# A change to a kernel

A Trainium2 kernel in raw Bass. Each change is traced through the code before it is run; then its result is given, and at the end why.

## The inputs

From the reference program:

~~~python
kernel_name = 'mk_adaln_attn_ffn_d1_seqx_r2_f6b2fd'
~~~

The reference program's inputs, by name, type and shape:

~~~text
x: float32 [8, 512, 512]
itok_B_0_30: int32 [8]
condB_zX: float32 [8]
condB_zY: float32 [8]
condB_zR: float32 [8]
L0_cond_weights: float32 [32, 512, 512]
L0_attn_time_maa_k: float32 [1, 1, 512]
L0_attn_time_maa_v: float32 [1, 1, 512]
L0_attn_time_maa_r: float32 [1, 1, 512]
L0_attn_time_maa_g: float32 [1, 1, 512]
L0_attn_time_decay: float32 [16, 1]
L0_attn_time_faaaa: float32 [16, 1]
L0_attn_Wr: float32 [512, 512]
L0_attn_Wk: float32 [512, 512]
L0_attn_Wv: float32 [512, 512]
L0_attn_Wg: float32 [512, 512]
L0_attn_Wo: float32 [512, 512]
L0_attn_ln_w: float32 [512]
L0_attn_ln_b: float32 [512]
L0_ffn_Wr: float32 [512, 8]
L0_ffn_br: float32 [8]
L0_ffn_W1: float32 [8, 512, 512]
L0_ffn_b1: float32 [8, 512]
L0_ffn_W2: float32 [8, 512, 512]
L0_ffn_b2: float32 [8, 512]
~~~

## The kernel

This version passes the check below. Parts that the changes do not touch are left out, as marked.

~~~python
from contextlib import ExitStack
import numpy as np
import concourse.bass as bass
from concourse import mybir
F32 = mybir.dt.float32
F32R = mybir.dt.float32r
I32 = mybir.dt.int32
ACT = mybir.ActivationFunctionType
ALU = mybir.AluOpType
AX = mybir.AxisListType
P = 128
B, T, D = 8, 512, 512
KT = D // P
H, N = 16, 32
G = P // N
E = 8
CAP = B * T // E
EW = D + 4
META_GATE, META_TOKEN = D, D + 1
TRASH_ROWS = 2 * CAP
GN_EPS = 1e-5 * 64
HUGE_RATE = 1e30
PV_, PK_, PR_, PG_ = range(4)
RING = 4
C_ID, C_TRI, C_BLK, C_LAG, C_GT, C_Q = (128 * i for i in range(6))
C_TAIL = 6 * 128
C_PRI = C_TAIL + 1
C_EOFF = C_PRI + E
C_TOK = C_EOFF + E
C_TRASH = C_TOK + KT
CW = C_TRASH + 2 * KT
# ... lines 32 to 43 left out
    def __init__(self, reg, off):
        self.reg, self.off = reg, off
    def __sub__(self, k):
        return Step(self.reg, self.off - k)
    def __add__(self, k):
        return Step(self.reg, self.off + k)
    def at(self, per, k):
        return self.reg * per + (self.off * per + k)
    def exists(self):
        return not isinstance(self.reg, int) or 0 <= self.reg + self.off < B
    def index(self):
        return self.reg + self.off
def wait(eng, sem, value):
    if isinstance(value, int) and value <= 0:
        return
    eng.wait_ge(sem, value)
def build(nc, x, subj, zxyr, wcond, maa, wproj, wo, decay_heads, decay_rows, bonus, ln_wb, router_w,
          router_b, w1, b1, w2, b2, consts, out):
    slots = nc.dram_tensor("slots", (2 * B * T, EW), F32).ap()
    ctx, attention_memory, experts_memory = ExitStack(), ExitStack(), ExitStack()
    with ctx:
        def sb(name, shape, dt=F32):
            return ctx.enter_context(nc.sbuf_tensor(name, shape, dt))
        def sb_a(name, shape, dt=F32):
            return attention_memory.enter_context(nc.sbuf_tensor(name, shape, dt))
        def sb_e(name, shape, dt=F32):
            return experts_memory.enter_context(nc.sbuf_tensor(name, shape, dt))
        def sem(name):
            return ctx.enter_context(nc.semaphore(name))
# ... lines 73 to 102 left out
        with ExitStack() as overlaid:
            xw = overlaid.enter_context(nc.sbuf_tensor("xw", [P, 2, KT, T], F32))
        mix_hi = sb_a("mix_hi", [P, RING, T], F32R)
        mix_lo = sb_a("mix_lo", [P, RING, T], F32R)
        hs = sb_a("hs", [P, KT, T + 1])
        kr = sb_a("kr", [P, 2, KT, T])
# ... lines 109 to 111 left out
        rbd = sb_a("rbd", [P, KT, G, P])
# ... lines 113 to 117 left out
        mixed = (kdec, st_old)
# ... lines 119 to 142 left out
        bank = [ctx.enter_context(nc.psum_tensor(f"bank{i}", [P, 512], F32)) for i in range(8)]
        LOW, HIGH = bank[:4], bank[4:]
# ... lines 145 to 150 left out
        s_xw = sem("s_xw")
        s_wp = [sem(f"s_wp{i}") for i in range(5)]
# ... lines 153 to 166 left out
        s_sc = sem("s_sc")
# ... lines 168 to 170 left out
        s_pv = sem("s_pv")
# ... lines 172 to 174 left out
        s_pev = sem("s_pev")
        s_hev = sem("s_hev")
# ... lines 177 to 182 left out
        s_diff = sem("s_diff")
        s_mixed = sem("s_mixed")
        s_mix = sem("s_mix")
# ... lines 186 to 188 left out
        s_st = sem("s_st")
# ... lines 190 to 193 left out
        NR = 31
# ... lines 195 to 197 left out
        s_rbd = sem("s_rbd")
# ... lines 199 to 218 left out
        N_ZERO = 16 * (E + 2)
        N_TAB = 2 + 2 * H + 3
        n_cst, n_cst2 = 6 * 16, 5 * 16
        def used_wait(eng, b, p, tt):
            if tt < KT - 1:
                wait(eng, s_used, b.at(12, 3 * p + tt + 1))
            else:
                wait(eng, s_proj, b.at(16, 4 * p + 4))
        def after_attention(eng, b):
            if b.exists():
                eng.wait_ge(s_pv, b.at(16, 16))
        def attention_bodies(eng, body):
            for b in range(2):
                body(Step(0, b))
            with eng.Fori(0, B - 3) as i:
                body(Step(i, 2))
            for b in range(B - 1, B + 2):
                body(Step(0, b))
        def load_weights(sp, t, e):
            n = t.index() * 2 + e
            sp.dma_start(w_raw[:, e, 0, :, :],
                         w1[bass.ds(n, 1)].rearrange("a (k p) f -> p (a k) f", p=P)).then_inc(s_we[e], 16)
            sp.dma_start(w_raw[:, e, 1, :, :],
                         w2[bass.ds(n, 1)].rearrange("a (k p) f -> p (a k) f", p=P)).then_inc(s_we[e], 16)
        def load_rows(sp, t, e):
            n = t.index() * 2 + e
            sp.dma_start(rows_sb[:, e, :],
                         slots[bass.ds(n * CAP, CAP)].rearrange("(p r) c -> p (r c)", r=KT)).then_inc(s_ein[e], 16)
            sp.dma_start(b2_sb[:, e, :], b2[bass.ds(n, 1)].to_broadcast([P, D])).then_inc(s_ein[e], 16)
        @block.sync
        def _(sp):
            sp.dma_start(subj_sb[:], subj).then_inc(s_subj, 16)
            sp.dma_start(cst[:], consts).then_inc(s_cst, 16)
            sp.dma_start(rate_h[:, 1, :], decay_heads.to_broadcast([P, H])).then_inc(s_cst, 16)
            sp.dma_start(rate_p[:, 1, :], decay_rows).then_inc(s_cst, 16)
            sp.dma_start(bonus_sb[:], bonus.to_broadcast([P, H])).then_inc(s_cst, 16)
            sp.dma_start(maa_sb[:], maa).then_inc(s_cst, 16)
            sp.dma_start(zs[:], zxyr.to_broadcast([P, 3, B])).then_inc(s_cst, 16)
            sp.wait_ge(s_subj, 16)
            def load_xw(b):
                s = sp.value_load(subj_sb[0:1, bass.ds(b.index(), 1)], min_val=0, max_val=wcond.shape[0] - 1)
                xs = x[bass.ds(b.index(), 1)].rearrange("a (p r) t -> (a p) r t", r=KT)
                ws = wcond[bass.ds(s, 1)].rearrange("a (p r) t -> (a p) r t", r=KT)
                for r in range(KT):
                    if (b - 1).exists():
                        used_wait(sp, b - 1, PG_, r)
                    sp.dma_start(xw[:, 0, r, :], xs[:, r, :]).then_inc(s_xw, 16)
                    sp.dma_start(xw[:, 1, r, :], ws[:, r, :]).then_inc(s_xw, 16)
            load_xw(Step(0, 0))
            sp.dma_start(lnwb[:], ln_wb).then_inc(s_cst2, 16)
            sp.dma_start(rw_sb[:], router_w.rearrange("(k p) e -> p k e", p=P)).then_inc(s_cst2, 16)
            sp.dma_start(rb_sb[:], router_b.to_broadcast([P, E])).then_inc(s_cst2, 16)
            sp.dma_start(b1_sb[:], b1).then_inc(s_cst2, 16)
            sp.dma_start(trash[:], consts[:, C_TOK:C_TOK + KT]).then_inc(s_cst2, 16)
            for p in range(5):
                src = wproj[p] if p < 4 else wo
                dst = p_raw[p] if p < 4 else wo_sb[:]
                sp.dma_start(dst, src.rearrange("(k p) o -> p k o", p=P)).then_inc(s_wp[p], 16)
            sp.wait_ge(s_plo, PR_ + 1)
            def body(b):
                if (b - 1).exists():
                    wait(sp, s_lap, (b - 2).at(20, 20))
                    wait(sp, s_lv, (b - 2).at(4, 4))
                    wait(sp, s_lq, (b - 2).at(4, 4))
                    wait(sp, s_store, (b - 2).at(16, 16))
                    sp.dma_start(x1h[:, 1:KT + 1, :],
                                 x[bass.ds((b - 1).index(), 1)].rearrange("a (p r) t -> (a p) r t", r=KT)
                                 ).then_inc(s_resid, 16)
                    sp.wait_ge(s_x1, (b - 1).at(4, 4))
                    sp.dma_start(out[bass.ds((b - 1).index() * T, T)].rearrange("(p r) t -> p r t", r=KT),
                                 x1h[:, 1:KT + 1, :]).then_inc(s_store, 16)
                    for lo, hi in ((1, 113), (113, P)):
                        sp.dma_start(x1h[lo:hi, 0, :], x1h[lo - 1:hi - 1, KT, :]).then_inc(s_halo, 16)
                    for lo, hi in ((0, 112), (112, P - 1)):
                        sp.dma_start(x1h[lo:hi, KT + 1, :], x1h[lo + 1:hi + 1, 1, :]).then_inc(s_halo, 16)
                    sp.dma_start(x1h[0:1, 0, :], x1h[0:1, 2, :]).then_inc(s_halo, 16)
                    sp.dma_start(x1h[P - 1:P, KT + 1, :], x1h[P - 1:P, KT - 1, :]).then_inc(s_halo, 16)
                if b.exists() and (b + 1).exists():
                    load_xw(b + 1)
# ... lines 298 to 321 left out
        def _(pe):
            def split_product(dst, lhs_hi, lhs_lo, rhs_hi, rhs_lo, start, stop):
                pe.matmul(dst, lhs_hi, rhs_hi, start=start, stop=False)
                pe.matmul(dst, lhs_hi, rhs_lo, start=False, stop=False)
                return pe.matmul(dst, lhs_lo, rhs_hi, start=False, stop=stop)
            def cond_tile(b, m, dst):
                if m == 0:
                    pe.wait_ge(s_xw, b.at(128, 128))
                for r in range(KT):
                    last = pe.matmul(dst[:], xw[:, 0, r, m * P:(m + 1) * P], xw[:, 1, r, :], start=r == 0, stop=r == KT - 1)
                last.then_inc(s_cond, 1)
            def project(b, p, banks, free):
                pe.wait_ge(s_plo, p + 1)
                for tt in range(KT):
                    pe.wait_ge(s_mix, b.at(16, 4 * p + tt + 1))
                    j = (4 * p + tt) % RING
                    for m in range(KT):
                        if tt == 0:
                            free(m)
                        ms = slice(m * P, (m + 1) * P)
                        if p == PV_:
                            operands = (mix_hi[:, j, ms], mix_lo[:, j, ms], p_hi[:, p, tt, :], p_lo[:, p, tt, :])
                        else:
                            operands = (p_hi[:, p, tt, ms], p_lo[:, p, tt, ms], mix_hi[:, j, :], mix_lo[:, j, :])
                        ins = split_product(banks[m][:], *operands, tt == 0, tt == KT - 1)
                        if tt == KT - 1:
                            ins.then_inc(s_proj, 1)
                    if tt < KT - 1:
                        ins.then_inc(s_used, 1)
            def output_product(b):
                pe.wait_ge(s_wp[4], 16)
                pe.wait_ge(s_z, b.at(4, 4))
                for r in range(KT):
                    nxt = b + 1
                    if nxt.exists():
                        pe.wait_ge(s_pev, nxt.at(16, 4 * PR_ + r + 1))
                    else:
                        wait(pe, s_sd, b.at(4, 4))
                        wait(pe, s_st, b.at(5, 5))
                    for k in range(KT):
                        last = pe.matmul(LOW[r][:], zt[:, k, r * P:(r + 1) * P], wo_sb[:, k, :],
                                         start=k == 0, stop=k == KT - 1)
                    last.then_inc(s_o, 1)
# ... lines 365 to 389 left out
            def prefix(b):
                pe.wait_ge(s_rt, b.at(NR, 8))
                if (b + 1).exists():
                    pe.wait_ge(s_x1, (b + 1).at(4, 2))
                pe.matmul(LOW[1][:, 0:E], tri, cnt[:], start=True, stop=False, skip_group_check=True)
                pe.matmul(LOW[1][:, E:2 * E], ones[:], cnt[:], start=False, stop=True,
                          skip_group_check=True).then_inc(s_pre, 1)
# ... lines 397 to 409 left out
            def bank_of_state(b, c):
                if c > 0:
                    wait(pe, s_st, b.at(5, (1, 2)[c - 1]))
                elif (b - 1).exists():
                    pe.wait_ge(s_x1, (b - 1).at(4, 3))
                else:
                    pe.wait_ge(s_pev, b.at(16, 4 * PR_ + 3))
            def k_transpose(b, c):
                bank_of_state(b, c)
                for g in range(KT):
                    last = pe.transpose(LOW[2][:, g * P:(g + 1) * P], kr[:, 0, g, c * P:(c + 1) * P], ident)
                last.then_inc(s_ktr, 1)
            def state_product(b, c):
                pe.wait_ge(s_kdec, b.at(3, c + 1))
                for g in range(KT):
                    last = pe.matmul(LOW[2][:, g * P:(g + 1) * P], kdec[:, g * P:(g + 1) * P],
                                     v_sb[:, c, g * P:(g + 1) * P], start=True, stop=True)
                last.then_inc(s_kv, 1)
            def bank_of_y(b, c):
                if c >= 2:
                    pe.wait_ge(s_sd, b.at(4, c - 1))
                elif (b - 2).exists():
                    pe.wait_ge(s_rt, (b - 2).at(NR, 1 if c == 0 else 12))
                elif (b - 1).exists():
                    pe.wait_ge(s_x1, (b - 1).at(4, c + 1))
                else:
                    pe.wait_ge(s_pev, b.at(16, 4 * PR_ + c + 1))
            def from_state(b, c):
                bank_of_y(b, c)
                pe.wait_ge(s_st, b.at(5, (1, 3, 5)[c - 1]))
                pe.wait_ge(s_rdec, b.at(3, c))
                for g in range(KT):
                    last = pe.matmul(LOW[c % 2][:, g * P:(g + 1) * P], state[:, c % 2, g, :], rdec[:, c % 2, g, :],
                                     start=g == 0, stop=False, skip_group_check=True)
                last.then_inc(s_inter, 1)
            def from_scores(b, c):
                if c == 0:
                    bank_of_y(b, 0)
                for g in range(KT):
                    pe.wait_ge(s_mask, b.at(16, 4 * c + g + 1))
                    for i in range(G):
                        h0 = g * P + i * N
                        last = pe.matmul(LOW[c % 2][i * N:(i + 1) * N, g * P:(g + 1) * P], v_sb[:, c, h0:h0 + N],
                                         att[:, g, i * P:(i + 1) * P], start=c == 0 and g == 0,
                                         stop=g == KT - 1, skip_group_check=True)
                    last.then_inc(s_pv, 1)
            def variance(b, c):
                pe.wait_ge(s_sq, b.at(8, 2 * c + 2))
                pe.matmul(LOW[c % 2][:], blk_mean[:], sq[:], start=True, stop=True).then_inc(s_var, 1)
            def cond_bank(b, m):
                if m > 0:
                    pe.wait_ge(s_hev, (b + 1).at(4, m))
                elif (b - 1).exists():
                    pe.wait_ge(s_x1, (b - 1).at(4, 4))
                else:
                    pe.wait_ge(s_pev, b.at(16, 4 * PR_ + 4))
            def body(b):
                if b.exists():
                    def free_v(m):
                        wait(pe, s_mask, b.at(16, 0))
                    def free_k(m):
                        if not (b - 1).exists():
                            if m == 0:
                                pe.wait_ge(s_hev, 4)
                        elif m < 2:
                            pe.wait_ge(s_sd, (b - 1).at(4, m + 3))
                        elif m == 2:
                            pe.wait_ge(s_st, (b - 1).at(5, 5))
                        else:
                            pe.wait_ge(s_hev, b.at(4, 4))
                    def free_r(m):
                        pe.wait_ge(s_pev, b.at(16, 4 * PK_ + m + 1))
                    def free_g(m):
                        pe.wait_ge(s_pev, b.at(16, m + 1))
                    project(b, PV_, HIGH, free_v)
                if (b - 1).exists():
                    variance(b - 1, KT - 1)
                if b.exists():
                    project(b, PK_, LOW, free_k)
                    project(b, PR_, LOW, free_r)
                if (b - 1).exists():
                    output_product(b - 1)
                if b.exists():
                    project(b, PG_, HIGH, free_g)
                if (b - 2).exists():
                    logits(b - 2)
                if not b.exists():
                    if (b - 2).exists():
                        prefix(b - 2)
                    return
                for c in range(KT):
                    if c == KT - 1 and (b + 1).exists():
                        cond_bank(b, c)
                        cond_tile(b + 1, c, LOW[3])
                    scores(b, c)
                    if c < KT - 1:
                        k_transpose(b, c)
                    if c > 0:
                        from_scores(b, c - 1)
                    elif (b - 2).exists():
                        prefix(b - 2)
                    if c < KT - 1 and (b + 1).exists():
                        cond_bank(b, c)
                        cond_tile(b + 1, c, LOW[3])
                    if c > 0:
                        variance(b, c - 1)
                    if c < KT - 1:
                        state_product(b, c)
                    if c > 0:
                        from_state(b, c)
                from_scores(b, KT - 1)
            for m in range(KT):
                if m == 0:
                    pe.wait_ge(s_cst, n_cst)
                    pe.wait_ge(s_init, 2)
                cond_tile(Step(0, 0), m, LOW[m])
            attention_bodies(pe, body)
            def e_transpose(t, e, first):
                pe.wait_ge(s_ein[e], t.at(32, 32))
                rows = rows_sb[:, e, :].rearrange("p (r c) -> p r c", r=KT)
                for k in range(KT):
                    if not first:
                        pe.wait_ge(s_relu, t.at(16, 8 * (e - 1) + 2 * k + 2))
                    for r in range(KT):
                        last = pe.transpose(LOW[k][:, r * P:(r + 1) * P], rows[:, r, k * P:(k + 1) * P], ident)
                    last.then_inc(s_etr, 1)
            def e_up(t, e):
                pe.wait_ge(s_wlo, t.at(4, 2 * e + 1))
                pe.wait_ge(s_xlo, t.at(8, 4 * e + 4))
                for k in range(KT):
                    for m in range(KT):
                        ins = split_product(LOW[m][:], w_hi[:, e, 0, k, m * P:(m + 1) * P],
                                            w_lo[:, e, 0, k, m * P:(m + 1) * P], xt_hi[:, k, :], xt_lo[:, k, :],
                                            k == 0, k == KT - 1)
                        if k == KT - 1:
                            ins.then_inc(s_up, 1)
# ... lines 546 to 576 left out
        def _(act):
# ... lines 578 to 589 left out
            def h_evac(b, m, src):
                if m == 0:
                    wait(act, s_mix, (b - 1).at(16, 16))
                act.wait_ge(s_cond, b.at(4, m + 1))
                act.activation(hs[:, m, 1:T + 1], src[:], ACT.Copy).then_inc(s_hev, 1)
            def w_high(t, e, w):
                if w == 0:
                    act.wait_ge(s_we[e], t.at(32, 32))
                act.activation(w_hi[:, e, w, :, :], w_raw[:, e, w, :, :], ACT.Copy).then_inc(s_whi, 1)
            def mix_high(b, t):
                j = t - RING
                if t == 0:
                    act.wait_ge(s_cond, b.at(4, 4))
                used_wait(act, b if j >= 0 else b - 1, (j % 16) // 4, j % 4)
                act.wait_ge(s_mixed, b.at(16, t + 1))
                act.activation(mix_hi[:, t % RING, :], mixed[t % 2][:], ACT.Copy).then_inc(s_mhi, 1)
            def p_high(p):
                if p == PV_:
                    act.wait_ge(s_wv, 3)
                else:
                    act.wait_ge(s_wp[p], 16)
                act.activation(p_hi[:, p, :, :], p_raw[p], ACT.Copy).then_inc(s_phi, 1)
# ... lines 612 to 619 left out
            def proj_evac(b, p, banks):
                for m in range(KT):
                    act.wait_ge(s_proj, b.at(16, 4 * p + m + 1))
                    if m == 0:
                        if p == PV_:
                            wait(act, s_pv, b.at(16, 0))
                        if p == PR_:
                            wait(act, s_rbd, b.at(16, 0))
                            act.wait_ge(s_plo, PG_ + 1)
                        if p == PG_:
                            wait(act, s_o, b.at(4, 0))
                    if p == PG_:
                        act.activation(zt[:, m, :].rearrange("p (r q) -> p r q", r=KT),
                                       banks[m][:].rearrange("p (q r) -> p r q", r=KT), ACT.Gelu).then_inc(s_pev, 1)
                    else:
                        o = v_sb[:, m, :] if p == PV_ else kr[:, p - PK_, m, :]
                        act.activation(o, banks[m][:], ACT.Copy).then_inc(s_pev, 1)
            def lap_factor(b, r):
                if r == 0:
                    act.wait_ge(s_x1, b.at(4, 4))
                    after_attention(act, b + 1)
                if r >= 2:
                    act.wait_ge(s_lap, b.at(20, 5 * (r - 2) + 5))
                act.sem_inc(s_act_on, 1)
                act.wait_ge(s_tab, N_TAB)
                act.activation(lq[:, r % 2, :], x1h[:, r + 1, :], ACT.Identity, bias=zq[:, 1, bass.ds(b.index(), 1)],
                               scale=zq[:, 0, bass.ds(b.index(), 1)]).then_inc(s_lq, 1)
            def du_evac(b):
                for k in range(KT):
                    act.wait_ge(s_dtr, b.at(4, k + 1))
                    if k >= 2:
                        act.wait_ge(s_log, b.at(4, k - 1))
                    act.activation(dut[:, k % 2, :], HIGH[k][:], ACT.Copy).then_inc(s_dev, 1)
            def body(b):
                now, before, last = b.exists(), (b - 1).exists(), (b - 2).exists()
                if last:
                    lap_factor(b - 2, 0)
                    lap_factor(b - 2, 1)
                if now:
                    mix_high(b, 4)
                    mix_high(b, 5)
                    proj_evac(b, PV_, HIGH)
                if before:
                    deviation(b - 1, KT - 1)
                if not now and before:
                    act.wait_ge(s_pv, 16 * B)
                    for e in range(2):
                        for w in range(2):
                            w_high(Step(0, 0), e, w)
                if now:
                    mix_high(b, 6)
                if before:
                    affine(b - 1, KT - 1)
                if now:
                    mix_high(b, 7)
                if last:
                    lap_factor(b - 2, 2)
                if now:
                    mix_high(b, 8)
                    proj_evac(b, PK_, LOW)
                    mix_high(b, 9)
                if last:
                    lap_factor(b - 2, 3)
                if now:
                    mix_high(b, 10)
                    mix_high(b, 11)
                    proj_evac(b, PR_, LOW)
                    for t in range(12, 16):
                        mix_high(b, t)
                    proj_evac(b, PG_, HIGH)
                if (b - 2).exists():
                    du_evac(b - 2)
                    act.wait_ge(s_rt, (b - 2).at(NR, 3))
                    act.activation(lg[:, 2, :, :], lg[:, 1, :, :], ACT.Exp).then_inc(s_rex, 1)
                if b.exists():
                    for c in range(KT):
                        if c == KT - 1 and (b + 1).exists():
                            h_evac(b + 1, c, LOW[3])
                            mix_high(b + 1, 0)
                        if c > 0:
                            squares(b, c - 1)
                        if c < KT - 1 and (b + 1).exists():
                            h_evac(b + 1, c, LOW[3])
                        if c == KT - 1 and (b + 1).exists():
                            mix_high(b + 1, 1)
                        if c > 0:
                            deviation(b, c - 1)
                            affine(b, c - 1)
                    if (b + 1).exists():
                        mix_high(b + 1, 2)
                        mix_high(b + 1, 3)
                    squares(b, KT - 1)
            def squares(b, c):
                act.wait_ge(s_pv, b.at(16, 4 * c + 4))
                if c >= 2:
                    act.wait_ge(s_z, b.at(4, c - 1))
                else:
                    wait(act, s_z, b.at(4, c - 2 + 1))
                act.activation(yc[:, c % 2, :], LOW[c % 2][:], ACT.Copy).then_inc(s_sq, 1)
                wait(act, s_nrm, b.at(8, 2 * c))
                act.activation(sq[:], LOW[c % 2][:], ACT.Square).then_inc(s_sq, 1)
            def deviation(b, c):
                act.wait_ge(s_var, b.at(4, c + 1))
                act.activation(sq[:], LOW[c % 2][:], ACT.Sqrt, bias=eps[:]).then_inc(s_sd, 1)
            def affine(b, c):
                act.wait_ge(s_nrm, b.at(8, 2 * c + 2))
                for g in range(KT):
                    y = yc[:, c % 2, g * P:(g + 1) * P]
                    act.activation(y, y, ACT.Identity, bias=lnwb[:, 1, g:g + 1], scale=lnwb[:, 0, g:g + 1]).then_inc(s_aff, 1)
            attention_bodies(act, body)
            def e_evac(t, e):
                for k in range(KT):
                    act.wait_ge(s_etr, t.at(8, 4 * e + k + 1))
                    act.activation(xt_hi[:, k, :], LOW[k][:], ACT.Copy).then_inc(s_xhi, 1)
# ... lines 734 to 762 left out
        def _(dve):
# ... lines 764 to 782 left out
            n_tab = N_TAB - 3
            dve.tensor_scalar(zq[:, 0, :], zs[:, 2, :], -1.0, None, ALU.mult).then_inc(s_tab, 1)
            dve.tensor_tensor(zq[:, 1, :], zs[:, 0, :], zs[:, 1, :], ALU.add).then_inc(s_tab, 1)
            dve.wait_ge(s_tab, n_tab + 2)
            dve.scalar_tensor_tensor(zq[:, 1, :], zq[:, 1, :], -2.0, zs[:, 2, :], ALU.mult, ALU.add).then_inc(s_tab, 1)
            def mixed_tile(b, t):
                p, tt = t // 4, t % 4
                m = mixed[t % 2][:]
                if p == PV_:
                    dve.wait_ge(s_hev, b.at(4, tt + 1))
                dve.tensor_tensor(m, hs[:, tt, 0:T], hs[:, tt, 1:T + 1], ALU.subtract).then_inc(s_diff, 1)
                dve.wait_ge(s_diff, b.at(16, t + 1))
                dve.scalar_tensor_tensor(m, m, maa_sb[:, p, tt:tt + 1], hs[:, tt, 1:T + 1],
                                         ALU.mult, ALU.add).then_inc(s_mixed, 1)
            def mixed_low(b, t):
                dve.wait_ge(s_mhi, b.at(16, t + 1))
                dve.tensor_tensor(mix_lo[:, t % RING, :], mixed[t % 2][:], mix_hi[:, t % RING, :].bitcast(F32),
                                  ALU.subtract).then_inc(s_mix, 1)
            def p_low(p):
                dve.wait_ge(s_phi, p + 1)
                dve.tensor_tensor(p_lo[:, p, :, :], p_raw[p], p_hi[:, p, :, :].bitcast(F32),
                                  ALU.subtract).then_inc(s_plo, 1)
            def laplacian(b, r):
                y = x1h[:, r + 1, :]
                s = b.index()
                lhr, lvr, lqr = lh[:, r % 2, :], lv[:, r % 2, :], lq[:, r % 2, :]
                if r == 0:
                    after_attention(dve, b + 1)
                dve.tensor_tensor(lhr[:, 1:D - 1], y[:, 0:D - 2], y[:, 2:D], ALU.add).then_inc(s_lap, 1)
                dve.tensor_scalar(lhr[:, 0:D:D - 1], y[:, 1:D - 1:D - 3], 2.0, None, ALU.mult).then_inc(s_lap, 1)
                dve.wait_ge(s_lq, b.at(4, r + 1))
                dve.tensor_tensor(lqr, lqr, y, ALU.mult).then_inc(s_lap, 1)
                dve.wait_ge(s_lap, b.at(20, 5 * r + 3))
                dve.scalar_tensor_tensor(lqr, lhr, zs[:, 0, bass.ds(s, 1)], lqr, ALU.mult, ALU.add).then_inc(s_lap, 1)
                dve.wait_ge(s_lap, b.at(20, 5 * r + 4))
                dve.wait_ge(s_lv, b.at(4, r + 1))
                dve.scalar_tensor_tensor(du[:, r, 0:D], lvr, zs[:, 1, bass.ds(s, 1)], lqr, ALU.mult,
                                         ALU.add).then_inc(s_lap, 1)
            def residual(b):
                dve.wait_ge(s_resid, b.at(16, 16))
                for r in range(KT):
                    dve.wait_ge(s_o, b.at(4, r + 1))
                    dve.tensor_tensor(x1h[:, r + 1, :], LOW[r][:], x1h[:, r + 1, :], ALU.add).then_inc(s_x1, 1)
            def bc_e(v):
                return v.unsqueeze(2).to_broadcast([P, KT, E])
            def bc_r(v):
                return v.unsqueeze(1).to_broadcast([P, KT, E])
            def router(b, part):
                n = [8 * part]
                def step(ins):
                    n[0] += 1
                    ins.then_inc(s_rt, 1)
                    return n[0]
                def after(k):
                    dve.wait_ge(s_rt, b.at(NR, k))
                L, S_, X_, EQ, CA, MK, PO, W_ = (lg[:, i, :, :] for i in range(8))
# ... lines 839 to 890 left out
                after(25)
                step(dve.tensor_scalar(trash[:], trash[:], float(T), None, ALU.add))
                step(dve.tensor_copy(du[:, :, META_GATE], gate))
                for r in range(KT):
                    step(dve.tensor_scalar(du[:, r, 0:D], du[:, r, 0:D], gate[:, r:r + 1], None, ALU.mult))
                assert n[0] == NR
            def r_spread(b, c):
                dve.wait_ge(s_pev, b.at(16, 12))
                wait(dve, s_sc, b.at(16, 4 * c))
                for i in range(G):
                    hp = slice(i * N, (i + 1) * N)
                    dve.tensor_copy(rbd[hp, :, i, :], kr[hp, 1, :, c * P:(c + 1) * P]).then_inc(s_rbd, 1)
            def mask(b, c, i):
                dve.wait_ge(s_sc, b.at(16, 4 * c + i + 1))
                if c > 0:
                    dve.wait_ge(s_pv, b.at(16, 4 * (c - 1) + i + 1))
                else:
                    wait(dve, s_pv, b.at(16, i - 3))
                dve.tensor_tensor(att[:, i, :], HIGH[i][:], decay[:, i, :, :].rearrange("p h q -> p (h q)"),
                                  ALU.mult).then_inc(s_mask, 1)
            def k_decay(b, c):
                dve.wait_ge(s_ktr, b.at(3, c + 1))
                wait(dve, s_kv, b.at(3, c))
                dve.tensor_tensor(kdec[:].rearrange("p (h n) -> p h n", n=N), LOW[2][:].rearrange("p (h n) -> p h n", n=N),
                                  kpow[:].unsqueeze(2).to_broadcast([P, H, N]), ALU.mult).then_inc(s_kdec, 1)
            def state_step(b, c):
                dve.wait_ge(s_kv, b.at(3, c + 1))
                new = st_new[:] if c else state[:, 1, :, :].rearrange("p g q -> p (g q)")
                if c == 0:
                    wait(dve, s_inter, b.at(3, 0))
                    wait(dve, s_wst, b.at(2, 0))
                dve.tensor_tensor(new.rearrange("p (g q) -> p g q", g=KT), LOW[2][:].rearrange("p (g q) -> p g q", g=KT),
                                  blk.unsqueeze(1).to_broadcast([P, KT, P]), ALU.mult).then_inc(s_st, 1)
                if c:
                    dve.wait_ge(s_st, b.at(5, 2 * c))
                    dve.wait_ge(s_wst, b.at(2, c))
                    dst = state[:, (c + 1) % 2, :, :].rearrange("p g q -> p (g q)")
                    dve.tensor_tensor(dst, st_new[:], st_old[:], ALU.add).then_inc(s_st, 1)
            def w_low(t, e, w):
                dve.wait_ge(s_whi, t.at(4, 2 * e + w + 1))
                dve.tensor_tensor(w_lo[:, e, w, :, :], w_raw[:, e, w, :, :], w_hi[:, e, w, :, :].bitcast(F32),
                                  ALU.subtract).then_inc(s_wlo, 1)
            def divide(b, c):
                dve.wait_ge(s_sd, b.at(4, c + 1))
                dve.reciprocal(sq[:], sq[:]).then_inc(s_nrm, 1)
                dve.wait_ge(s_nrm, b.at(8, 2 * c + 1))
                dve.tensor_tensor(yc[:, c % 2, :], yc[:, c % 2, :], sq[:], ALU.mult).then_inc(s_nrm, 1)
            def body(b):
                now, before, last = b.exists(), (b - 1).exists(), (b - 2).exists()
                if last:
                    dve.wait_ge(s_halo, (b - 2).at(96, 96))
                    dve.wait_ge(s_scat, (b - 2).at(64, N_ZERO))
                for t in range(4, 16):
                    if now:
                        mixed_tile(b, t)
                    if last and t in (4, 5, 9, 11):
                        laplacian(b - 2, (4, 5, 9, 11).index(t))
                    if t == 7 and before:
                        divide(b - 1, KT - 1)
                    if now:
                        mixed_low(b, t)
                if now:
                    r_spread(b, 0)
                if before:
                    residual(b - 1)
                if last:
                    router(b - 2, 0)
                if not now and before:
                    for e in range(2):
                        for w in range(2):
                            w_low(Step(0, 0), e, w)
                if not now:
                    router(b - 2, 1)
                    return
                for c in range(KT):
                    v_mix = c == KT - 1 and (b + 1).exists()
                    if v_mix:
                        mixed_tile(b + 1, 0)
                    for i in range(G):
                        mask(b, c, i)
                        if i == 0 and c < KT - 1:
                            k_decay(b, c)
                        if i == 1 and v_mix:
                            mixed_low(b + 1, 0)
                    if c < KT - 1:
                        r_spread(b, c + 1)
                        state_step(b, c)
                    if v_mix:
                        mixed_tile(b + 1, 1)
                    if c > 0:
                        divide(b, c - 1)
                    if c == 0 and last:
                        router(b - 2, 1)
                    if v_mix:
                        mixed_low(b + 1, 1)
                        for t in (2, 3):
                            mixed_tile(b + 1, t)
                            mixed_low(b + 1, t)
            dve.wait_ge(s_cst2, n_cst2)
            wv = p_raw[PV_].rearrange("p k (h n) -> p k h n", n=N)
            dve.wait_ge(s_wp[PV_], 16)
            dve.tensor_reduce(vmean[:], wv, AX.X, ALU.add).then_inc(s_wv, 1)
            dve.wait_ge(s_wv, 1)
            dve.tensor_scalar(vmean[:], vmean[:], 1.0 / N, None, ALU.mult).then_inc(s_wv, 1)
            dve.wait_ge(s_wv, 2)
            dve.tensor_tensor(wv, wv, vmean[:].unsqueeze(3).to_broadcast([P, KT, H, N]), ALU.subtract).then_inc(s_wv, 1)
            p_low(PV_)
            for t in range(KT):
# ... lines 999 to 1015 left out
            def x_low(t, e):
                for k in range(KT):
                    dve.wait_ge(s_xhi, t.at(8, 4 * e + k + 1))
                    dve.tensor_tensor(xt_lo[:, k, :], LOW[k][:], xt_hi[:, k, :].bitcast(F32),
                                      ALU.subtract).then_inc(s_xlo, 1)
            def hidden_low(t, e):
                for m in range(KT):
                    dve.wait_ge(s_relu, t.at(16, 8 * e + 2 * m + 2))
                    dve.tensor_tensor(ht_lo[:, m, :], ht[:, m, :], ht_hi[:, m, :].bitcast(F32),
                                      ALU.subtract).then_inc(s_hlo, 1)
            def results(t, e):
                for r in range(KT):
                    dve.wait_ge(s_down, t.at(8, 4 * e + r + 1))
                    dve.tensor_tensor(res[:, e, r, :], HIGH[r][:], b2_sb[:, e, :], ALU.add).then_inc(s_b2, 1)
                for r in range(KT):
                    dve.wait_ge(s_b2, t.at(8, 4 * e + r + 1))
                    dve.tensor_scalar(res[:, e, r, :], res[:, e, r, :], gate_e[:, e, r:r + 1], None,
                                      ALU.mult).then_inc(s_gate, 1)
# ... lines 1034 to 1048 left out
            with dve.Fori(0, E // 2 - 2) as i:
                pair(Step(i, 1), False)
            pair(Step(0, E // 2 - 1), True)
        @block.gpsimd
        def _(pool):
            pool.wait_ge(s_init, 6)
            for e in range(E):
                pool.dma_start(slots[e * CAP:(e + 1) * CAP].rearrange("(p r) c -> p r c", r=KT), du[:]).then_inc(s_scat, 16)
            for e in range(2):
                at = B * T + e * CAP
                pool.dma_start(out[at:at + CAP].rearrange("(p r) c -> p r c", r=KT), du[:, :, 0:D]).then_inc(s_scat, 16)
            pool.wait_ge(s_cst2, n_cst2)
            pool.wait_ge(s_exp, 2 + H + 1 + KT + 1)
            def vertical(b, r):
                pool.wait_ge(s_halo, b.at(96, 96))
                if r == 0:
                    after_attention(pool, b + 1)
                if r >= 2:
                    pool.wait_ge(s_lap, b.at(20, 5 * (r - 2) + 5))
                pool.tensor_tensor(lv[:, r % 2, :], x1h[:, r, :], x1h[:, r + 2, :], ALU.add).then_inc(s_lv, 1)
            def r_decay(b, c):
                pool.wait_ge(s_pev, b.at(16, 12))
                if c == 1 and (b - 2).exists():
                    pool.wait_ge(s_log, (b - 2).at(4, 4))
                if c >= 3:
                    pool.wait_ge(s_inter, b.at(3, c - 2))
                else:
                    wait(pool, s_inter, b.at(3, 0))
                pool.tensor_tensor(rdec[:, c % 2, :, :], kr[:, 1, :, c * P:(c + 1) * P], rpow[:], ALU.mult).then_inc(s_rdec, 1)
            def state_decay(b, c):
                pool.wait_ge(s_st, b.at(5, 2 * c - 1))
                pool.tensor_tensor(st_old[:].rearrange("p (g q) -> p g q", g=KT), state[:, c % 2, :, :],
                                   wpow[:].unsqueeze(2).to_broadcast([P, KT, P]), ALU.mult).then_inc(s_wst, 1)
            def z_product(b, c):
                pool.wait_ge(s_aff, b.at(16, 4 * c + 4))
                pool.wait_ge(s_pev, b.at(16, 16))
                q = P // KT
                z = zt[:].rearrange("p g (r q) -> p g r q", r=KT)[:, :, :, c * q:(c + 1) * q]
                pool.tensor_tensor(z, yc[:, c % 2, :].rearrange("p (g q r) -> p g r q", g=KT, r=KT), z,
                                   ALU.mult).then_inc(s_z, 1)
            def scatter(b):
                pool.wait_ge(s_rt, b.at(NR, NR))
                pool.sem_inc(s_pool_on, 1)
                pool.wait_ge(s_scat, N_ZERO)
                for r in range(KT):
                    pool.indirect_dma_start(slots, bass.IndirectOffsetOnAxis(slot_i[:, r:r + 1], 0),
                                            du[:, r, :], None).then_inc(s_scat, 16)
            def body(b):
                for r in range(KT):
                    if (b - 2).exists():
                        vertical(b - 2, r)
                    if r == 1 and (b - 1).exists():
                        z_product(b - 1, KT - 1)
                if b.exists():
                    r_decay(b, 1)
                    r_decay(b, 2)
                if (b - 2).exists():
                    scatter(b - 2)
                if b.exists():
                    state_decay(b, 1)
                    z_product(b, 0)
                    r_decay(b, 3)
                    state_decay(b, 2)
                    for c in range(1, KT - 1):
                        z_product(b, c)
            attention_bodies(pool, body)
            def add_rows(t, e):
                pool.wait_ge(s_tok, t.at(8, 4 * e + 4))
                for r in range(KT):
                    pool.wait_ge(s_gate, t.at(8, 4 * e + r + 1))
                    pool.sem_inc(s_pool_on, 1)
                    pool.wait_ge(s_store, 16 * B)
                    pool.indirect_dma_start(out, bass.IndirectOffsetOnAxis(tok_i[:, e, r:r + 1], 0),
                                            res[:, e, r, :], None, compute_op=ALU.add).then_inc(s_add[e], 16)
            with pool.Fori(0, E // 2) as i:
                for e in range(2):
# ... lines 1125 to 1127 left out
def kernel(x, itok_B_0_30, condB_zX, condB_zY, condB_zR, L0_cond_weights, L0_attn_time_maa_k, L0_attn_time_maa_v,
# ... lines 1129 to 1133 left out
    def channels(a):
        return np.asarray(a).reshape(KT, P).T
# ... lines 1136 to 1159 left out
    args = [nc.dram_tensor(k, a.shape, mybir.dt.from_np(a.dtype), kind="ExternalInput").ap()
            for k, a in arrays.items()]
    out = nc.dram_tensor("out_rows", (B * T + TRASH_ROWS, D), F32, kind="ExternalOutput").ap()
# ... lines 1163 to 1166 left out
~~~

## The check

Each version is built for the chip and then run in the instruction-level simulator with its race detector on. The run must end, and the outputs must be finite and agree with the reference within bounds. A version can fail by a data race, a semaphore race, a deadlock, NaN or inf, wrong values, a read of memory that it has not written, or a refusal by the build. The simulator fills memory that was never written with NaN and refuses most reads of bytes that still belong to an earlier tile.

## Change 1, to the kernel above

~~~diff
--- before.py
+++ after.py
@@ -248,6 +248,8 @@
         @block.sync
         def _(sp):
             sp.dma_start(subj_sb[:], subj).then_inc(s_subj, 16)
+            for r in range(KT):
+                sp.dma_start(xw[:, 0, r, :], x[0].rearrange("(p r) t -> p r t", r=KT)[:, r, :]).then_inc(s_xw, 16)
             sp.dma_start(cst[:], consts).then_inc(s_cst, 16)
             sp.dma_start(rate_h[:, 1, :], decay_heads.to_broadcast([P, H])).then_inc(s_cst, 16)
             sp.dma_start(rate_p[:, 1, :], decay_rows).then_inc(s_cst, 16)
@@ -262,7 +264,7 @@
                 for r in range(KT):
                     if (b - 1).exists():
                         used_wait(sp, b - 1, PG_, r)
-                    sp.dma_start(xw[:, 0, r, :], xs[:, r, :]).then_inc(s_xw, 16)
+                        sp.dma_start(xw[:, 0, r, :], xs[:, r, :]).then_inc(s_xw, 16)
                     sp.dma_start(xw[:, 1, r, :], ws[:, r, :]).then_inc(s_xw, 16)
             load_xw(Step(0, 0))
             sp.dma_start(lnwb[:], ln_wb).then_inc(s_cst2, 16)
@@ -330,7 +332,7 @@
                 for r in range(KT):
                     last = pe.matmul(dst[:], xw[:, 0, r, m * P:(m + 1) * P], xw[:, 1, r, :], start=r == 0, stop=r == KT - 1)
                 last.then_inc(s_cond, 1)
-            def project(b, p, banks, free):
+            def project(b, p, banks, free, between=None):
                 pe.wait_ge(s_plo, p + 1)
                 for tt in range(KT):
                     pe.wait_ge(s_mix, b.at(16, 4 * p + tt + 1))
@@ -348,6 +350,8 @@
                             ins.then_inc(s_proj, 1)
                     if tt < KT - 1:
                         ins.then_inc(s_used, 1)
+                    if tt == 0 and between:
+                        between()
             def output_product(b):
                 pe.wait_ge(s_wp[4], 16)
                 pe.wait_ge(s_z, b.at(4, 4))
@@ -481,9 +485,13 @@
                         pe.wait_ge(s_pev, b.at(16, 4 * PK_ + m + 1))
                     def free_g(m):
                         pe.wait_ge(s_pev, b.at(16, m + 1))
-                    project(b, PV_, HIGH, free_v)
-                if (b - 1).exists():
-                    variance(b - 1, KT - 1)
+                    def last_variance():
+                        if (b - 1).exists():
+                            variance(b - 1, KT - 1)
+                    project(b, PV_, HIGH, free_v, last_variance)
+                else:
+                    if (b - 1).exists():
+                        variance(b - 1, KT - 1)
                 if b.exists():
                     project(b, PK_, LOW, free_k)
                     project(b, PR_, LOW, free_r)
@@ -511,12 +519,14 @@
                     if c < KT - 1 and (b + 1).exists():
                         cond_bank(b, c)
                         cond_tile(b + 1, c, LOW[3])
-                    if c > 0:
+                    if 0 < c < KT - 1:
                         variance(b, c - 1)
                     if c < KT - 1:
                         state_product(b, c)
                     if c > 0:
                         from_state(b, c)
+                    if c == KT - 1:
+                        variance(b, c - 1)
                 from_scores(b, KT - 1)
             for m in range(KT):
                 if m == 0:
@@ -657,15 +667,11 @@
                     lap_factor(b - 2, 1)
                 if now:
                     mix_high(b, 4)
+                if before:
+                    deviation(b - 1, KT - 1)
+                if now:
                     mix_high(b, 5)
                     proj_evac(b, PV_, HIGH)
-                if before:
-                    deviation(b - 1, KT - 1)
-                if not now and before:
-                    act.wait_ge(s_pv, 16 * B)
-                    for e in range(2):
-                        for w in range(2):
-                            w_high(Step(0, 0), e, w)
                 if now:
                     mix_high(b, 6)
                 if before:
@@ -684,6 +690,7 @@
                     mix_high(b, 10)
                     mix_high(b, 11)
                     proj_evac(b, PR_, LOW)
+                    r_spread(b, 0)
                     for t in range(12, 16):
                         mix_high(b, t)
                     proj_evac(b, PG_, HIGH)
@@ -691,6 +698,11 @@
                     du_evac(b - 2)
                     act.wait_ge(s_rt, (b - 2).at(NR, 3))
                     act.activation(lg[:, 2, :, :], lg[:, 1, :, :], ACT.Exp).then_inc(s_rex, 1)
+                if not before:
+                    act.wait_ge(s_pv, 16 * B)
+                    for e in range(2):
+                        for w in range(2):
+                            w_high(Step(0, 0), e, w)
                 if b.exists():
                     for c in range(KT):
                         if c == KT - 1 and (b + 1).exists():
@@ -698,6 +710,8 @@
                             mix_high(b + 1, 0)
                         if c > 0:
                             squares(b, c - 1)
+                        if c < KT - 1:
+                            r_spread(b, c + 1)
                         if c < KT - 1 and (b + 1).exists():
                             h_evac(b + 1, c, LOW[3])
                         if c == KT - 1 and (b + 1).exists():
@@ -709,6 +723,12 @@
                         mix_high(b + 1, 2)
                         mix_high(b + 1, 3)
                     squares(b, KT - 1)
+            def r_spread(b, c):
+                act.wait_ge(s_pev, b.at(16, 12))
+                wait(act, s_sc, b.at(16, 4 * c))
+                for i in range(G):
+                    hp = slice(i * N, (i + 1) * N)
+                    act.activation(rbd[hp, :, i, :], kr[hp, 1, :, c * P:(c + 1) * P], ACT.Copy).then_inc(s_rbd, 1)
             def squares(b, c):
                 act.wait_ge(s_pv, b.at(16, 4 * c + 4))
                 if c >= 2:
@@ -788,9 +808,6 @@
             def mixed_tile(b, t):
                 p, tt = t // 4, t % 4
                 m = mixed[t % 2][:]
-                if p == PV_:
-                    dve.wait_ge(s_hev, b.at(4, tt + 1))
-                dve.tensor_tensor(m, hs[:, tt, 0:T], hs[:, tt, 1:T + 1], ALU.subtract).then_inc(s_diff, 1)
                 dve.wait_ge(s_diff, b.at(16, t + 1))
                 dve.scalar_tensor_tensor(m, m, maa_sb[:, p, tt:tt + 1], hs[:, tt, 1:T + 1],
                                          ALU.mult, ALU.add).then_inc(s_mixed, 1)
@@ -894,12 +911,6 @@
                 for r in range(KT):
                     step(dve.tensor_scalar(du[:, r, 0:D], du[:, r, 0:D], gate[:, r:r + 1], None, ALU.mult))
                 assert n[0] == NR
-            def r_spread(b, c):
-                dve.wait_ge(s_pev, b.at(16, 12))
-                wait(dve, s_sc, b.at(16, 4 * c))
-                for i in range(G):
-                    hp = slice(i * N, (i + 1) * N)
-                    dve.tensor_copy(rbd[hp, :, i, :], kr[hp, 1, :, c * P:(c + 1) * P]).then_inc(s_rbd, 1)
             def mask(b, c, i):
                 dve.wait_ge(s_sc, b.at(16, 4 * c + i + 1))
                 if c > 0:
@@ -940,27 +951,26 @@
                 if last:
                     dve.wait_ge(s_halo, (b - 2).at(96, 96))
                     dve.wait_ge(s_scat, (b - 2).at(64, N_ZERO))
+                LAP_AT = (4, 5, 9, 11)
                 for t in range(4, 16):
                     if now:
                         mixed_tile(b, t)
-                    if last and t in (4, 5, 9, 11):
-                        laplacian(b - 2, (4, 5, 9, 11).index(t))
-                    if t == 7 and before:
+                    if last and t in LAP_AT:
+                        laplacian(b - 2, LAP_AT.index(t))
+                    if t == 6 and before:
                         divide(b - 1, KT - 1)
                     if now:
                         mixed_low(b, t)
-                if now:
-                    r_spread(b, 0)
                 if before:
                     residual(b - 1)
                 if last:
                     router(b - 2, 0)
-                if not now and before:
-                    for e in range(2):
-                        for w in range(2):
-                            w_low(Step(0, 0), e, w)
                 if not now:
                     router(b - 2, 1)
+                    if not before:
+                        for e in range(2):
+                            for w in range(2):
+                                w_low(Step(0, 0), e, w)
                     return
                 for c in range(KT):
                     v_mix = c == KT - 1 and (b + 1).exists()
@@ -973,16 +983,15 @@
                         if i == 1 and v_mix:
                             mixed_low(b + 1, 0)
                     if c < KT - 1:
-                        r_spread(b, c + 1)
                         state_step(b, c)
                     if v_mix:
                         mixed_tile(b + 1, 1)
+                        mixed_low(b + 1, 1)
                     if c > 0:
                         divide(b, c - 1)
                     if c == 0 and last:
                         router(b - 2, 1)
                     if v_mix:
-                        mixed_low(b + 1, 1)
                         for t in (2, 3):
                             mixed_tile(b + 1, t)
                             mixed_low(b + 1, t)
@@ -1052,6 +1061,7 @@
         @block.gpsimd
         def _(pool):
             pool.wait_ge(s_init, 6)
+            pool.wait_ge(s_wp[4], 16)
             for e in range(E):
                 pool.dma_start(slots[e * CAP:(e + 1) * CAP].rearrange("(p r) c -> p r c", r=KT), du[:]).then_inc(s_scat, 16)
             for e in range(2):
@@ -1059,6 +1069,16 @@
                 pool.dma_start(out[at:at + CAP].rearrange("(p r) c -> p r c", r=KT), du[:, :, 0:D]).then_inc(s_scat, 16)
             pool.wait_ge(s_cst2, n_cst2)
             pool.wait_ge(s_exp, 2 + H + 1 + KT + 1)
+            def difference(b, t):
+                if t < KT:
+                    pool.wait_ge(s_hev, b.at(4, t + 1))
+                    if t == 0 and (b - 1).exists():
+                        pool.wait_ge(s_st, (b - 1).at(5, 5))
+                if t >= 2:
+                    pool.wait_ge(s_mix, b.at(16, t - 1))
+                elif (b - 1).exists():
+                    pool.wait_ge(s_mix, b.at(16, t - 1))
+                pool.tensor_tensor(mixed[t % 2][:], hs[:, t % 4, 0:T], hs[:, t % 4, 1:T + 1], ALU.subtract).then_inc(s_diff, 1)
             def vertical(b, r):
                 pool.wait_ge(s_halo, b.at(96, 96))
                 if r == 0:
@@ -1094,23 +1114,49 @@
                     pool.indirect_dma_start(slots, bass.IndirectOffsetOnAxis(slot_i[:, r:r + 1], 0),
                                             du[:, r, :], None).then_inc(s_scat, 16)
             def body(b):
-                for r in range(KT):
-                    if (b - 2).exists():
-                        vertical(b - 2, r)
-                    if r == 1 and (b - 1).exists():
-                        z_product(b - 1, KT - 1)
-                if b.exists():
+                now, before, last = b.exists(), (b - 1).exists(), (b - 2).exists()
+                if now:
+                    difference(b, 4)
+                if last:
+                    vertical(b - 2, 0)
+                    vertical(b - 2, 1)
+                if now:
+                    difference(b, 5)
+                    difference(b, 6)
+                if before:
+                    z_product(b - 1, KT - 1)
+                if now:
+                    difference(b, 7)
+                    difference(b, 8)
+                if last:
+                    vertical(b - 2, 2)
+                if now:
+                    difference(b, 9)
+                    difference(b, 10)
+                if last:
+                    vertical(b - 2, 3)
+                if now:
+                    for t in range(11, 16):
+                        difference(b, t)
                     r_decay(b, 1)
                     r_decay(b, 2)
-                if (b - 2).exists():
+                if last:
                     scatter(b - 2)
-                if b.exists():
+                if now:
                     state_decay(b, 1)
                     z_product(b, 0)
                     r_decay(b, 3)
                     state_decay(b, 2)
-                    for c in range(1, KT - 1):
-                        z_product(b, c)
+                    z_product(b, 1)
+                    if (b + 1).exists():
+                        difference(b + 1, 0)
+                        difference(b + 1, 1)
+                    z_product(b, 2)
+                    if (b + 1).exists():
+                        difference(b + 1, 2)
+                        difference(b + 1, 3)
+            for t in range(KT):
+                difference(Step(0, 0), t)
             attention_bodies(pool, body)
             def add_rows(t, e):
                 pool.wait_ge(s_tok, t.at(8, 4 * e + 4))
~~~

### Trace

Step 1. The hunks in order.
- SP: four `xw[:, 0, r, :]` loads of `x[0]` on s_xw go ahead of the constants. `load_xw` keeps its x part only under `(b - 1).exists()`.
- PE: `project` gains `between`. The last variance (LOW[1], sq, s_var) runs after tile 0 of PV. `variance(b, 2)` goes after `from_state(b, 3)`.
- ACT: `deviation(b - 1, 3)` moves ahead of `mix_high(b, 5)`. The w_high block moves below the `du_evac` block with the condition `if not before`. `r_spread` (rbd, s_rbd) is new there.
- DVE: the subtraction into mixed, its s_hev wait and r_spread leave. `divide` moves to t == 6, `mixed_low(b + 1, 1)` ahead of `divide`, and w_low under `not now` and `not before`.
- Pool: a wait on s_wp[4], `difference` (mixed, hs, s_diff), and a new order of vertical, z_product and difference.

Step 2. s_xw and xw. For batch 0, four early x loads and four w loads give 8 * 16 = 128, and `cond_tile` waits `b.at(128, 128)` = 128. For batch 1 all eight loads are issued, giving 256, as awaited. The early view `"(p r) t -> p r t"` of `x[0]` picks the same row 4p + r as the old view. xw is 2 * 4 * 512 * 4 = 16384 bytes. mix_hi plus mix_lo is the same size and is allocated after xw is released. Could the early load meet a mix write? `mix_high` at t == 0 carries `act.wait_ge(s_cond, b.at(4, 4))`, and the s_cond products follow the full 128. That closes it.

Step 3. Last variance inside PV. For b = 1, PE does tile 0 after s_mix 17, then waits s_sq at 8. ACT issued `squares(0, 3)` at the end of body(0), before anything of body(1), so no cycle arises there. The product writes LOW[1] while PV works in HIGH. The sum is single (`start=True, stop=True`) and in another bank, so it disturbs no open group in HIGH.

Step 4. `variance(b, 2)` after `from_state(b, 3)`. It writes LOW[0]. The state product for c = 3 goes to LOW[1] and waits `s_sd` at `b.at(4, 2)`, which is deviation 1, produced by variance 1 in trip c = 2. It needs rdec 3, whose Pool instruction follows `z_product(b, 0)`. Nothing there needs variance 2, so the order is feasible.

Step 5. Deviation and divide. ACT: mix_high 4, deviation, mix_high 5. Deviation needs s_var 4 of the previous batch, which PE issues after s_mix tile 0, already available. DVE at t == 6 waits s_sd at 4, issued before mix_high 5. Affine follows mix_high 6, and that needs only s_mixed 7, issued before `divide` on DVE. Pool issues difference 5 and 6 before `z_product(b - 1, 3)`, so no circle closes here.

Step 6. `difference`. mixed is `(kdec, st_old)`. For t = 2, the wait `s_mix` at `b.at(16, 1)` says tile 0's subtraction of mix_hi is done, so kdec is free. For t = 4 it is value 3, tile 2. For t = 0 of a later batch, `s_st` at `(b - 1).at(5, 5)` covers the final read of st_old. state_step 2 itself waited s_kv at 3, so kdec is free too. The hs read is behind s_hev, and the next hs write waits s_mix 16 of the batch. Both operands are in SBUF, which Pool may use. DVE's `dve.wait_ge(s_diff, b.at(16, t + 1))` remains and orders the consumer. The initial fill of hs column 0 is in left-out lines; no finding is taken from it.

Step 7. `r_spread` on ACT. For batch 0, the wait s_pev 12 is met by PV, PK and PR evacuations, all ahead on the same engine. It writes rbd and gives 4 increments. Spread c + 1 waits s_sc at 4(c + 1), so PE's reads of the former content are over. `def r_spread` stands after `def body` but before `attention_bodies(act, body)`, so the name resolves. kr is overwritten in the next batch behind s_rbd at 16. The copies start at partitions 0, 32, 64 and 96.

Step 8. The w_high block: which trips run it? The old guard was `if not now and before`, true only for b = 8 (B = 8). The new one is `if not before:`, at the level of `if (b - 2).exists():`, so `now` does not guard it. `before` is `(b - 1).exists()`. `attention_bodies` begins with `body(Step(0, 0))`. `Step(0, 0) - 1` is `Step(0, -1)`, reg is an int, and `0 <= -1` is false. So at b = 0 the condition is true and ACT meets `act.wait_ge(s_pv, 16 * B)`, value 128. It was perhaps meant for b = 9 only, where `before` is false as well.

Step 9. Can s_pv reach 128 while ACT stands there? Its only printed increments are in `from_scores`, 4 per call, 16 per batch, so all eight batches must finish. ACT in body(0) has done PV, PK, PR and PG evacuations and `r_spread(b, 0)`. The loop with `h_evac(b + 1, ...)`, `squares` and `r_spread(b, c + 1)` lies after the wait. PE in body(0) needs `from_state(0, 2)`, where `bank_of_y` waits s_sd at 1, from `deviation(0, 0)`, also beyond ACT's wait. `variance(0, 0)` waits s_sq at 2, from `squares(0, 0)`, beyond it too. In trip c = 1 PE's `from_scores(0, 0)` gives at most 4 increments before `variance(0, 0)` stops it. So s_pv stays at 4 or less against 128. ACT waits for PE and PE for ACT.

Step 10. Does another engine break it? DVE's `divide(0, 0)` waits s_sd from ACT. Pool's `z_product(0, 0)` waits s_aff from ACT. SP only loads. None increments s_pv, so the circle holds on every schedule.

Step 11. The DVE side is nested under `if not now:` and `if not before:`, true only at b = 9, so only ACT's guard lost a term. ACT would also run w_high a second time at b = 9, but that point is never reached. The added Pool wait on s_wp[4] at 16 is met by SP's unconditional fifth weight load.

Step 12. Weighing. Accesses before the stop (early xw loads, difference on kdec and st_old, r_spread on rbd) are ordered by the waits of steps 2, 6 and 7, as far as printed. The certain fault is the wait for 128 in ACT's first body. The forecast is that the simulator stops with every engine waiting, inside batch 0.

Verdict before the run: it deadlocks (chance of passing: 2 in 100).

### Result

The version deadlocked.

~~~text
DeadlockException: Deadlock detected!
simulate(): machine quiescent with 29 timeline(s) still parked — deadlock:
  Core 0: ACT waits for PE, PE waits for ACT.
  The program has branches, so an instruction said to be still to come may never run.
  Core 0: ACT is stuck at I-3453 (EventSemaphore, just before kernel.py:608): s_pv (Sem127) is 0 and must be >= 128. PE I-690 (Matmult, kernel.py:456) would add 1, but comes 12 instructions after I-673, where PE is stuck; 63 more instructions would add to it.
  Core 0: PE is stuck at I-673 (Matmult, kernel.py:411): s_rbd (Sem153) is 4 and must be >= 8. ACT I-3461 (Activatio
~~~

## Trying a fix

Steps 8 and 9 found this fault: ACT is stuck at s_pv 0 against 128, the wait under `if not before:` met at b = 0. PE, stuck with s_rbd 4 against 8, lacks `r_spread(0, 1)` beyond it. The guard must also require `not now`.

~~~diff
--- before.py
+++ after.py
@@ -699,5 +699,5 @@
                     act.wait_ge(s_rt, (b - 2).at(NR, 3))
                     act.activation(lg[:, 2, :, :], lg[:, 1, :, :], ACT.Exp).then_inc(s_rex, 1)
-                if not before:
+                if not now and not before:
                     act.wait_ge(s_pv, 16 * B)
                     for e in range(2):
~~~

The block now runs only at b = 9, when all 128 increments of s_pv can arrive, and its four w_high calls pair with the four w_low calls that DVE makes there. No count or space changes. Batches from 1 on run for the first time: printed waits for the moved variance, divide, difference and r_spread show no circle, but the left-out expert loads and memory overlays could still hide a fault. Chance of passing: 85 in 100.

The patched version passed the check.

The run confirms that the guard was the fault, and the simulator got past batch 0 with no other failure; the patched version was not run on a chip. The patch cures the fault: the block with its wait for all of s_pv now runs in ACT's last body alone. It adds no order and gives up no part of the change. DVE's matching block already has both conditions, so no other place needs mending. The moved hunks passed together and none was tested alone.

## Why change 1 failed

A wait for the final count of a semaphore may stand only where every increment can arrive without the waiting engine's later work. The old guard `if not now and before` ensured that: it was true at b = 8 alone. A chip would hang too (not run): no schedule meets these waits, and the Trainium skill's page on debugging hangs lists unsatisfiable semaphore waits as a cause.

The trace in hindsight. The forecast was right. Step 8 decided it by evaluating the guard at b = 0.

Step 9 misplaces PE's stop: "before `variance(0, 0)` stops it". PE never reaches that call. It stops before `from_scores(0, 0)`, so s_pv is 0, and the bound "4 or less" still holds. The step puts `r_spread(b, c + 1)` beyond ACT's wait but does not say that PE waits for it; that s_rbd wait is in left-out lines, and only the message shows it.

Step 5 says that mix_high 6 "needs only s_mixed 7". Its `used_wait` also waits s_used at `b.at(12, 3)`, which PE gives after tile 2 of PV. No circle follows from that, because `proj_evac(b, PV_, HIGH)` stands ahead of it and already waits for all of PV.

The patched version shows that the orders checked in steps 2 to 7 pass the simulator together. Step 6 left the fill of hs column 0 to unprinted lines.

To carry over. When a once-only block with a wait for a final count moves to a new guard in a software-pipelined body, evaluate that guard for the first trip as well as the last, since `(b - 1).exists()` is false at both ends.
